# A change to a kernel

A Trainium2 kernel in raw Bass. Each change is traced through the code before it is run; then its result is given, and at the end why.

## The inputs

From the reference program:

~~~python
kernel_name = 'mk_vit_tower_d2_tok_img768_r4_172b73'
~~~

The reference program's inputs, by name, type and shape:

~~~text
x: float32 [128, 3, 64, 64]
L0_tok_ln_gamma: float32 [3840]
L0_tok_ln_beta: float32 [3840]
L0_tok_W: float32 [192, 3840]
L0_tok_b: float32 [192]
L0_attn_w_qkv: float32 [576, 192]
L0_attn_b_qkv: float32 [576]
L0_attn_w_proj: float32 [192, 192]
L0_attn_b_proj: float32 [192]
L0_ffn_gate_w: float32 [192, 4]
L0_ffn_gate_b: float32 [4]
L0_ffn_gate_center: float32 [4]
L0_ffn_w1: float32 [4, 192, 768]
L0_ffn_b1: float32 [4, 768]
L0_ffn_w2: float32 [4, 768, 192]
L0_ffn_b2: float32 [4, 192]
L1_attn_w_key: float32 [512, 192]
L1_attn_w_value: float32 [512, 192]
L1_attn_w_query: float32 [512, 192]
L1_attn_w_gate: float32 [8, 192]
L1_attn_w_out: float32 [192, 512]
L1_ffn_w_fc: float32 [192, 6144]
L1_ffn_w_proj: float32 [6144, 192]
L1_ffn_w_gate: float32 [192, 8]
~~~

## The kernel

This version passes the check below. Parts that the changes do not touch are left out, as marked.

~~~python
from contextlib import ExitStack
import concourse.bass as bass
from concourse import mybir
F32 = mybir.dt.float32
BF16 = mybir.dt.bfloat16
I32 = mybir.dt.int32
I16 = mybir.dt.int16
U32 = mybir.dt.uint32
ALU = mybir.AluOpType
ACT = mybir.ActivationFunctionType
AX = mybir.AxisListType
IMGS, CH, SIDE = 128, 3, 64
PATCH = 16
GRID = SIDE // PATCH
NTOK = GRID * GRID
TOKS = IMGS * NTOK
DIM = 192
# ... lines 18 to 22 left out
K1 = DIM - 128
# ... lines 24 to 30 left out
E0, E1 = 4, 8
HID = 768
HCH = HID // 128
UPW = HID + HID // 2
TILES0 = (TOKS + E0 * 127) // 128
TILES1 = (2 * TOKS + E1 * 127) // 128
NH1, DK1 = 8, 64
C_ID, C_TRI, C_ONE = 0, 128, 256
C_PA, C_PB, C_KE, C_KO = 384, 385, 386, 387
C_DEC, C_SEL = 388, 404
# ... lines 41 to 45 left out
C_END = C_SEG + E0 * 16 + E1 * 32
# ... lines 47 to 49 left out
TOK_ROWS = (0, 3, 1, 2)
SUM_AT = {"y0": 0, "y3": 6, "m2": 2, "y1": 4, "y2": 0}
TURN_AT = {0: 6, 3: 6, 1: 4, 2: 0}
# ... lines 53 to 64 left out
def build(nc, x_strips, x_blocks, tok_w, tok_w_un, tok_gb, tok_b, consts, qkv_w, qkv_b, proj_w, proj_b,
          gate0_w, gate0_b, ffn0_a, ffn0_b, ffn0_2, ffn0_b2, lin_q, lin_kT, lin_vT, lin_oT, lin_gT,
          gate1_w, ffn1_a, ffn1_b, ffn1_2, rows0, rows1, made0, made1, out):
    with ExitStack() as ctx:
        def sb(name, shape, dt=F32):
            return ctx.enter_context(nc.sbuf_tensor(name, shape, dt))
        sems = {}
        def sem(name):
            if name not in sems:
                sems[name] = ctx.enter_context(nc.semaphore(name))
            return sems[name]
        cst = sb("cst", [128, C_END])
        h = sb("h", [128, NTOK, DIM])
        xn = sb("xn", [128, NTOK, DIM])
        xT0 = sb("xT0", [128, TOKS])
        xT1 = sb("xT1", [128, TOKS])
        arena = sb("arena", [128, 33024])
        stat = sb("stat", [128, 512])
        def view(off, shape, dt=F32, parts=slice(0, 128)):
            words = 1
            for n in shape:
                words *= n
            if dt in (BF16, I16):
                words //= 2
            v = arena[parts, off:off + words]
            if dt != F32:
                v = v.bitcast(dt)
            if len(shape) == 2:
                v = v.rearrange("p (a b) -> p a b", a=shape[0])
            if len(shape) == 3:
                v = v.rearrange("p (a b c) -> p a b c", a=shape[0], b=shape[1])
            if len(shape) == 4:
                v = v.rearrange("p (a b c d) -> p a b c d", a=shape[0], b=shape[1], c=shape[2])
            return v
        ident = cst[:, C_ID:C_ID + 128]
        ones = cst[:, C_ONE:C_ONE + 128]
        mask_a, mask_b = cst[:, C_PA:C_PA + 1], cst[:, C_PB:C_PB + 1]
        mask_ke, mask_ko = cst[:, C_KE:C_KE + 1], cst[:, C_KO:C_KO + 1]
        at = 0
# ... lines 104 to 127 left out
        wpT0 = sb("wpT0", [128, DIM], BF16)
        wpT1 = sb("wpT1", [K1 + 3, DIM], BF16)
# ... lines 130 to 136 stand in the diff
        F1 = dict(n=1, E=E1, sel=2, tiles=TILES1, rows=K1, w1a=ffn1_a, w1b=ffn1_b, w2=view(0, [E1 * HCH * DIM]),
                  seg=C_SEG + E0 * 16, src=rows1, made=made1)
        F0 = dict(n=0, E=E0, sel=1, tiles=TILES0, rows=K1 + 1, w1a=ffn0_a, w1b=ffn0_b, w2=view(f0_at, [E0 * HCH * DIM]),
# ... lines 140 to 142 left out
        w_up = view(up_at, [6, UPW])
        assert up_at + 6 * UPW <= 33024
        b1_rows = sb("b1_rows", [E0 * HCH, 128])
        b1_all = sb("b1_all", [128, E0 * HCH])
# ... lines 147 to 152 stand in the diff
        iota_bf = sb("iota_bf", [128, 128], BF16)
        te_i = sb("te_i", [1, 4, 40], I32)
        pk = sb("pk", [128, 2, NTOK])
        xnf = xn[:].rearrange("p a b -> p (a b)")
# ... lines 157 to 162 left out
        at = E1 * HCH * DIM
        wqn = view(at, [4, DIM]); at += 4 * DIM
        wkT0 = view(at, [512]); at += 512
        wkT1 = view(at, [512]); at += 512
        wvT0 = view(at, [512]); at += 512
        wvT1 = view(at, [512]); at += 512
        woT = view(at, [4, DIM]); at += 4 * DIM
        wgT0 = view(at, [8]); at += 8
        wgT1 = view(at, [8]); at += 8
        wgx0 = view(at, [8, 16]); at += 128
        wgx1 = view(at, [8, 16]); at += 128
        k0bd = view(at, [4, 32]); at += 128
        v0bd = view(at, [4, 32]); at += 128
        A0 = view(at, [128]); at += 128
        A1 = view(at, [128]); at += 128
# ... lines 178 to 183 stand in the diff
            for k in (0, 2, 4):
                step(k, k, 0)
# ... lines 186 to 196 left out
            return xT1[:, 512:512 + per * F["tiles"]].bitcast(BF16).rearrange("p (c a k) -> p c a k", c=per, a=2)
# ... lines 198 to 202 left out
        S = view(12288, [16, HEADS * 16])
# ... lines 204 to 215 left out
        ps = ctx.enter_context(nc.psum_tensor("ps", [128, 8, 512], F32))
# ... lines 217 to 229 left out
            return sum_ps(f"y{t // GRID}", t % GRID)
        def of_row(x, i):
# ... lines 232 to 237 stand in the diff
        def _(sp):
            def weights_in(b):
# ... lines 240 to 264 left out
            for tile, part, row, n in QKV_TILES:
                sp.dma_start(wnat[part:part + n, tile, :], qkv_w[row:row + n, :]).then_inc(sem("wnat_in"), 16)
                col = 128 * tile + part
                sp.dma_start(wT1[K1:K1 + 1, col:col + n], qkv_b[:, row:row + n]).then_inc(sem("bias_in"), 16)
            for c in range(2):
                sp.dma_start(wnat[0:96, 5 + c, :], proj_w[96 * c:96 * c + 96, :]).then_inc(sem("wnat_in"), 16)
            for c in range(2):
                sp.dma_start(proj_b_col[:, c:c + 1], proj_b[:, 96 * c:96 * c + 96].rearrange("o a -> a o")).then_inc(sem("bias_in"), 16)
            sp.dma_start(b1_rows[:], ffn0_b[K1:K1 + 1, :].rearrange("o (a b) -> (o a) b", b=128)).then_inc(sem("bias_in"), 16)
            sp.dma_start(gate_w0[0][:], gate0_w[0:128, :]).then_inc(sem("gate_in"), 16)
            sp.dma_start(gate_w1[0][:], gate0_w[128:DIM + 1, :]).then_inc(sem("gate_in"), 16)
            sp.dma_start(gate_c[K1:K1 + 1, :], gate0_b).then_inc(sem("gate_in"), 16)
            sp.dma_start(gate_w0[1][:], gate1_w[0:128, :]).then_inc(sem("gate_in"), 16)
# ... lines 278 to 285 stand in the diff
                n = F["n"]
                sp.wait_ge(sem(f"tiles_ready{n}"), 1)
                for k in range(F["tiles"]):
# ... lines 289 to 293 left out
                    for half in range(2):
                        sp.dma_start(w_up[64 * half:64 * half + 64, u, HID:UPW],
                                     F["w1b"][0:K1, bass.ds(e + half * (HID // 2), HID // 2)]).then_inc(sem(f"up_in{u}"), 16)
# ... lines 297 to 299 left out
                    sp.wait_ge(sem(f"y_st{n}{u}"), 16 * ((F["tiles"] + 2 - u) // 3))
# ... lines 301 to 325 left out
            def link(ins):
                steps[0] += 1
                ins.then_inc(sem("pool_step"), 1)
                pool.wait_ge(sem("pool_step"), steps[0])
# ... lines 330 to 374 left out
        def _(act):
            steps = [0]
            def link(ins):
                steps[0] += 1
                ins.then_inc(sem("act_step"), 1)
                act.wait_ge(sem("act_step"), steps[0])
# ... lines 381 to 387 left out
            for n, (P, b) in enumerate(TRIPLES + [(None, 0), (None, 1)]):
                if n >= 4:
                    act.wait_ge(sem("beta_added"), n - 3)
                for c in range(3):
                    src, col = (w_un[:, 3 * b + c, :], 54 + 3 * b + c) if P is None else (w_sh[:, w_chunk(P, b) + c, :], 30 + w_chunk(P, b) + c)
# ... lines 393 to 395 left out
            act.activation(tok_bc[:], ps[:, 4:6, 0:DIM], ACT.Copy).then_inc(sem("tok_bc_ready"), 1)
            def norms(stage, i):
# ... lines 398 to 407 stand in the diff
            def turned(n):
                i = TOK_ROWS[n]
                act.wait_ge(sem("xT_ps"), n + 1)
                for x, rws, off in ((xT0, slice(0, 128), 0), (xT1, slice(0, K1), 1)):
                    if n < 3 or off == 0:
                        act.activation(of_row(x[rws], i), ps[rws, TURN_AT[i] + off, :].rearrange("p (j b) -> p b j", j=4),
                                       ACT.Copy).then_inc(sem(f"xT{off}_ready"), 1)
# ... lines 415 to 424 left out
            act.activation(wT0[:, 512:576], ps[:, 7, 0:64], ACT.Copy)
            act.activation(wT1[0:K1, 0:512], ps[0:K1, 2, :], ACT.Copy)
# ... lines 427 to 436 stand in the diff
                parts = slice(0, 64) if mt == 2 else slice(0, 128)
                src = qk_ps(n, parts)
                if mt == 1:
                    src = src.rearrange("p (a m t) -> p a m t", m=2, t=4)
# ... lines 441 to 472 left out
            values(2, 4)
# ... lines 474 to 480 stand in the diff
            Sh = Ee[:, 1536:3072]
            link(act.activation(Sh, Sh, ACT.Identity, bias=stat[:, 10:11], scale=stat[:, 504:505]))
            act.activation(dist[:, 1536:3072], Sh, ACT.Relu, bias=stat[:, 505:506]).then_inc(sem("lev_act"), 1)
            act.wait_ge(sem("lev_act"), 1)
            v_rows = v_sb.rearrange("p t (h d) -> p (t h) d", h=HEADS)
            def on_diagonal(j, part):
                act.wait_ge(sem("r_ready"), 1)
                b = part_of[part][1]
                act.activation(vbd[:, b, j, :], v_rows[:, b], ACT.Copy, scale=stat[:, 244 + j:245 + j]).then_inc(sem("v_act"), 1)
# ... lines 490 to 518 left out
            thirds(1)
# ... lines 520 to 525 stand in the diff
                                     bias=stat[:, 10:11], scale=stat[:, 504:505])
            link(ins)
            act.activation(aq[:, 8:16].rearrange("p a b -> p (a b)"), o1[:, 8:16].rearrange("p a b -> p (a b)"), ACT.Relu,
                           bias=stat[:, 505:506]).then_inc(sem("aq_act"), 1)
            for tq in range(4):
                act.wait_ge(sem("aqT_ps"), tq + 1)
                act.activation(turned_to(aqT1[0:K1], tq), turned_from(ps[0:K1, 6 + tq % 2, :].bitcast(BF16)[:, 0:512]),
                               ACT.Copy).then_inc(sem("aq_act"), 1)
# ... lines 534 to 538 left out
            def gelus(F):
# ... lines 540 to 557 left out
                act.wait_ge(sem(f"rows_out{n}"), 64)
# ... lines 559 to 579 stand in the diff
            act.activation(A0.rearrange("p (c s) -> p c s", c=4), blocks(slice(0, 128), 0), ACT.Copy)
# ... lines 581 to 612 stand in the diff
                pe.wait_ge(sem("mm_diag"), n + 1)
                pe.matmul(ps[:, bank, 384:386], ones[0:2, :], stat[0:2, 4:6], start=True, stop=True).then_inc(sem("mm_ps"), 1)
# ... lines 615 to 644 left out
            for n, (name, strip, P) in enumerate((("y0", 1, 1), ("y3", 3, 0), ("m2", 2, 2), ("y1", 1, 0), ("y2", 3, 1))):
# ... lines 646 to 653 left out
                for b in COLS:
                    if n >= 3 and b in (-1, 0):
                        pe.wait_ge(sem("x_less"), 2 * (n - 3) + 1 + (b == 0))
                    if (name, b) == ("m2", 1):
# ... lines 658 to 660 left out
                        pe.matmul(ps[:, 4, 0:DIM], ones, sum_g[:, 0, :], start=True, stop=True)
                        pe.matmul(ps[:, 5, 0:DIM], ones, sum_b[:, 0, :], start=True, stop=False)
# ... lines 663 to 671 stand in the diff
                        pe.wait_ge(sem("wfq_ready"), 1)
                        turned_weights(0, slice(0, 128))
                    for c, j in columns(b):
                        w = w_row[:, 3 * (b + 1) + c, :] if P == 2 else w_of(P, b, c)
                        mm = part(name, j, strip, slice(0, 128), w, b, c)
                mm.then_inc(sem("tok_ps"), 1)
            pe.wait_ge(sem("m2_out"), 1)
            turned_weights(1, slice(128, DIM)).then_inc(sem("wT_ps"), 1)
# ... lines 680 to 687 left out
                pe.wait_ge(sem("xT0_ready"), g + 1)
                pe.wait_ge(sem("xT1_ready"), g + 1)
# ... lines 690 to 707 left out
            def scores(g):
# ... lines 709 to 714 left out
                for tl in range(4):
                    for j in range(4):
                        col = 128 * (4 * g + tl) + 32 * j
                        for chunk in range(2):
                            for r in range(4 if chunk == 0 else 2):
                                rows = slice(32 * r, 32 * r + 32)
# ... lines 721 to 723 left out
                                mm = pe.matmul(o.rearrange("p a s m -> p s a m"), (q1 if chunk else q0)[rows, col:col + 32],
                                               (kk1 if chunk else kk0)[rows, col // 32, :].rearrange("p (s a m) -> p s a m", s=2, a=2),
                                               start=True, stop=True, skip_group_check=True)
# ... lines 727 to 734 stand in the diff
            for g in range(4):
# ... lines 736 to 744 left out
            for c in range(2):
                pe.transpose(psb[3][:, 96 * c:96 * c + 96], wp_bf[:, c, 0:128], identb[0:96, 0:96])
                pe.transpose(psb[3][0:K1, DIM + 96 * c:DIM + 96 * c + 96], wp_bf[:, c, 128:DIM], identb[0:96, 0:96])
# ... lines 748 to 753 stand in the diff
                pe.wait_ge(sem("wTr_ready"), tq + 1)
                pe.wait_ge(sem("v_act"), 12 if tq < 2 else 16)
                o = o_of(tq)
                for hd in range(HEADS):
                    for tt in range(4):
                        T = 4 * tq + tt
# ... lines 760 to 765 stand in the diff
            for tq in range(4):
# ... lines 767 to 770 left out
                for j in range(4):
                    mm = pe.transpose(psb[6 + tq % 2][0:K1, 128 * j:128 * j + 128], aq[:, 4 * tq + j, 128:DIM], identb)
                mm.then_inc(sem("aqT_ps"), 1)
# ... lines 774 to 779 left out
            for t in range(NTOK):
                o = ps[:, t // 2, DIM * (t % 2):DIM * (t % 2) + DIM]
                pe.matmul(o, a0[:, :, t], wpT0[:], start=True, stop=False)
                mm = pe.matmul(o, a1[:, :, t], wpT1[:], start=False, stop=True)
                if t % 2:
                    mm.then_inc(sem("p_ps"), 1)
# ... lines 786 to 812 stand in the diff
                pe.matmul(ps[:, 5, 0:cols], cst[:, C_TRI:C_TRI + 128], oh, start=True, stop=True)
                pe.matmul(ps[:, 6, 0:cols], ones, oh, start=True, stop=True).then_inc(sem("rank_ps"), 1)
                pe.wait_ge(sem("hot"), n + 1)
                for c in range(16 * F["sel"]):
                    mm = pe.matmul(ps[:, 7, 0:2 * F["tiles"]], place[:, c, :], in_tile(F)[:, c].rearrange("p a k -> p (a k)"),
                                   start=(c == 0), stop=(c == 16 * F["sel"] - 1))
                mm.then_inc(sem("inverse_ps"), 1)
            def experts(F):
# ... lines 821 to 878 left out
                pe.wait_ge(sem(f"ffn_in{n}"), 16 if n == 0 else 16 * E1 // 2)
                pairs_of(pe, N, step)
# ... lines 881 to 910 stand in the diff
            for c in range(4):
                mm = pe.matmul(ps[32 * c:32 * c + 32, 7, 0:DIM], v0bd[:, c, :], woT[:, c, :], start=True, stop=True)
            mm.then_inc(sem("lin_ab"), 1)
            pe.wait_ge(sem("lin_a"), 1)
            for half in range(2):
                for n in range(2):
                    tb = 2 * half + n
                    pe.matmul(ps[:, 2 + tb, :], A0, xT0[:, 512 * tb:512 * tb + 512], start=True, stop=False)
                for n in range(2):
# ... lines 920 to 931 stand in the diff
        def _(dve):
            steps = [0]
            def link(ins):
                steps[0] += 1
                ins.then_inc(sem("dve_step"), 1)
                dve.wait_ge(sem("dve_step"), steps[0])
# ... lines 938 to 944 left out
            def layer_norm(i):
# ... lines 946 to 957 left out
                dve.scalar_tensor_tensor(stat[:, 480 + 4 * i:484 + 4 * i], mv[:, :, 0], -1.0, y, ALU.mult,
                                         ALU.mult).then_inc(sem("near_xn"), 1)
# ... lines 960 to 962 left out
                ins.then_inc(sem("xn_ready"), 1)
            st = stat[:, 288:384].rearrange("p (a b) -> p a b", a=NTOK)
            def ln_stats(start, end):
                for t in range(start, end):
                    ins = dve.bn_stats(st[:, t], h[:, t, :])
# ... lines 968 to 1001 stand in the diff
                    continue
                dve.wait_ge(sem("wg_scaled"), n + 1)
                rows = slice(64, 128) if P == 0 else slice(0, 64)
# ... lines 1005 to 1127 left out
            def keys(g, mt):
# ... lines 1129 to 1134 left out
                dve.tensor_scalar(of_keys(kk, 1, i), src, mask_ko[parts], None, ALU.mult).then_inc(sem("k_dve"), 1)
            keys(0, 2)
            keys(1, 2)
            dve.wait_ge(sem("xT_ps"), 4)
            i = TOK_ROWS[3]
            dve.tensor_copy(of_row(xT1[0:K1], i), ps[0:K1, TURN_AT[i] + 1, :].rearrange("p (j b) -> p b j", j=4)
                            ).then_inc(sem("xT1_ready"), 1)
            for g in (2, 3):
                keys(g, 1)
                keys(g, 2)
            dve.wait_ge(sem("gate_in"), 80)
            dve.tensor_tensor(gate_w1[0][K1:K1 + 1, :], gate_w1[0][K1:K1 + 1, :], gate_c[K1:K1 + 1, :],
                              ALU.subtract).then_inc(sem("gate_bias"), 1)
            dve.wait_ge(sem("cst_in"), 16)
            dve.tensor_copy(iota_bf[:], cst[:, C_IOTA128:C_IOTA128 + 128])
            link(dve.tensor_scalar(stat[:, 268:270], cst[:, C_TILE:C_TILE + 2], K1 + 1.0, cst[:, C_P:C_P + 1], ALU.add, ALU.is_le))
            dve.tensor_scalar(stat[:, 268:270], stat[:, 268:270], -1.0, None, ALU.mult)
            dve.tensor_scalar(stat[:, 510:512].bitcast(I32), cst[:, C_PA:C_PA + 2], 2139095040.0, None, ALU.mult)
# ... lines 1153 to 1268 left out
            level_scalars(1, stat[:, 240:242], 2, 4, 3)
            for tq in range(2):
# ... lines 1271 to 1276 stand in the diff
            link(dve.tensor_scalar(stat[:, 14:15], from_top, -1.0, ROUND, ALU.mult, ALU.subtract))
            link(dve.tensor_scalar(row, ps[r3, 4, DIM:2 * DIM], stat[r3, 14:15], None, ALU.mult))
# ... lines 1279 to 1286 left out
            dve.tensor_scalar(pbc[:, 0, :], ps[:, 4, 0:DIM], scale, -1.0, ALU.mult, ALU.mult).then_inc(sem("wp_ready"), 1)
# ... lines 1288 to 1303 left out
            for c in range(2):
                half = flat(pp[:, 8 * c:8 * c + 8])
                if c == 0:
                    link(dve.tensor_scalar(half, half, inv, ROUND, ALU.mult, ALU.add))
                    link(dve.tensor_scalar(half, half, stat[:, 14:15], ROUND, ALU.min, ALU.subtract))
# ... lines 1309 to 1315 stand in the diff
                link(dve.tensor_reduce(most, p, AX.X, ALU.max))
# ... lines 1317 to 1321 left out
            def route(F):
                n, E, sel, N = F["n"], F["E"], F["sel"], F["tiles"]
                cols, per = E * 16 * sel, 16 * sel
                lg = rt[:, 0:16 * E].rearrange("p (t e) -> p t e", e=E)
                ex = rt[:, 128:128 + 16 * E].rearrange("p (t e) -> p t e", e=E)
# ... lines 1327 to 1340 stand in the diff
                    link(dve.tensor_reduce(a16, lg, AX.X, ALU.max))
                    dve.tensor_tensor(ex, lg, a16.unsqueeze(2).to_broadcast(wide), ALU.subtract).then_inc(sem("soft_in"), 1)
# ... lines 1343 to 1407 left out
            def copies(F):
# ... lines 1409 to 1434 left out
                for k in range(4):
# ... lines 1436 to 1460 stand in the diff
                for half in range(2):
                    r = slice(64 * half, 64 * half + 64)
                    ins = dve.tensor_copy(bd[r, :, 16 * half:16 * half + 16], ps[r, 4 + n, :].rearrange("p (c s) -> p c s", c=4)[:, :, 0:16])
                ins.then_inc(sem("lin_bd"), 1)
# ... lines 1465 to 1491 stand in the diff
                for t in range(NTOK):
# ... lines 1493 to 1566 left out
def kernel(**inputs):
# ... lines 1568 to 1571 left out
    args = {n: nc.dram_tensor(n, a.shape, F32, kind="ExternalInput").ap() for n, a in arrays.items()}
    args["out"] = nc.dram_tensor("out", (IMGS, NTOK, DIM), F32, kind="ExternalOutput").ap()
    for n, tiles in enumerate((TILES0, TILES1)):
        args[f"rows{n}"] = nc.dram_tensor(f"rows{n}", (TOKS, DIM), F32).ap()
        args[f"made{n}"] = nc.dram_tensor(f"made{n}", ((n + 1) * TOKS + 128 * tiles, DIM), F32).ap()
# ... lines 1577 to 1579 left out
~~~

## The check

Each version is built for the chip and then run in the instruction-level simulator with its race detector on. The run must end, and the outputs must be finite and agree with the reference within bounds. A version can fail by a data race, a semaphore race, a deadlock, NaN or inf, wrong values, a read of memory that it has not written, or a refusal by the build. The simulator fills memory that was never written with NaN and refuses most reads of bytes that still belong to an earlier tile.

## Change 1, to the kernel above

~~~diff
--- before.py
+++ after.py
@@ -130,7 +130,6 @@
         proj_b_col = sb("proj_b_col", [96, 2])
         wrow = sb("wrow", [96, 2, 3, 128])
         low = sb("low", [128, 7, DIM])
-        lgT = low.rearrange("p a b -> p (a b)")[:, 0:512]
         identb_sb = sb("identb", [128, 128], BF16)
         pbc = sb("pbc", [128, 2, DIM])
         f0_at = 21504
@@ -147,6 +146,8 @@
         gate_w0 = [sb("gate0_w0", [128, E0]), sb("gate1_w0", [128, E1])]
         gate_w1 = [sb("gate0_w1", [K1 + 1, E0]), sb("gate1_w1", [K1, E1])]
         gate_c = sb("gate_c", [K1 + 1, E0])
+        gate_neg = [[sb(f"gate{n}_neg{c}", [rows, E]) for c, rows in enumerate((128, K1))] for n, E in enumerate((E0, E1))]
+        gate_b = sb("gate_b", [128, E0])
         rt = sb("rt", [128, 1664])
         from_i = sb("from_i", [128, 40], I32)
         to_i = sb("to_i", [128, 40], I32)
@@ -178,6 +179,8 @@
         Bo = view(at, [DIM]); at += DIM
         PT = view(at, [TOKS]); at += TOKS
         ltmp = view(at, [64]); at += 64
+        first0 = view(at, [NTOK]); at += NTOK
+        first1 = view(at, [NTOK]); at += NTOK
         assert at <= f0_at
         def pairs_of(eng, tiles, step):
             rounds = (tiles - 11) // 6
@@ -232,6 +235,21 @@
             return x.rearrange("p (b t) -> p b t", t=NTOK)[:, :, 4 * i:4 * i + 4]
         def of_keys(kk, which, i):
             return kk.rearrange("p a (s m t) -> p a s m t", s=2, m=2)[:, :, which, :, 4 * i:4 * i + 4]
+        def turn_bank(stage, i):
+            return 2 * (i % 2) + (2 if stage == 3 else 0)
+        def xT1_half(stage, i):
+            r = 64 * (i % 2) if stage == 2 else 0
+            return xT1[r:r + K1, 512 * i:512 * i + 512]
+        def lin_ps(t):
+            return ps[:, (6, 7, 0)[t // 2 % 3], DIM * (t % 2):DIM * (t % 2) + DIM]
+        def gate_ps(n):
+            at = 432 + 8 * n
+            if n == 2:
+                return ps[:, 4, 456:456 + E0]
+            E = (E0, E1)[n]
+            return ps[:, 4, at:at + E], ps[0:K1, 4, at + E:at + 2 * E]
+        def lg_of(n, E):
+            return ps[:, (4, 1)[n], 0:NTOK * E].rearrange("p (t e) -> p t e", e=E)
         def qk_ps(n, parts):
             return ps[parts, QK_BANKS[n % 4], :]
         @block.sync
@@ -278,8 +296,7 @@
             sp.dma_start(gate_w1[1][:], gate1_w[128:DIM, :]).then_inc(sem("gate_in"), 16)
             def rows_out(F):
                 for i in range(4):
-                    sp.wait_ge(sem("xn_ready"), 4 * (1 + 2 * F["n"]) + i + 1)
-                    sp.wait_ge(sem("xn_act"), 4 * (1 + 2 * F["n"]) + i + 1)
+                    sp.wait_ge(sem("xn_act"), 4 * (1 + F["n"]) + i + 1)
                     sp.dma_start(F["src"].rearrange("(b t) c -> b t c", t=NTOK)[:, 4 * i:4 * i + 4, :],
                                  xn[:, 4 * i:4 * i + 4, :]).then_inc(sem(f"rows_out{F['n']}"), 16)
             def up_weights(F):
@@ -398,10 +415,12 @@
                 for t in (4 * i + 2, 4 * i + 3):
                     ins = act.activation(xn[:, t, :], h[:, t, :], ACT.Identity, bias=stat[:, 480 + t:481 + t], scale=stat[:, 464 + t:465 + t])
                 ins.then_inc(sem("xn_act"), 1)
-            def all_norms(stage):
-                act.wait_ge(sem("near_xn"), 4 + 2 * stage)
+            def all_norms(n):
+                act.wait_ge(sem("near_xn"), 5 + 2 * n)
                 for i in range(4):
-                    norms(stage, i)
+                    for t in range(4 * i, 4 * i + 4):
+                        ins = act.activation(xn[:, t, :], h[:, t, :], ACT.Identity, bias=stat[:, 480 + t:481 + t], scale=stat[:, 464 + t:465 + t])
+                    ins.then_inc(sem("xn_act"), 1)
             def first_norms(n):
                 act.wait_ge(sem("near_xn"), n + 1)
                 norms(0, TOK_ROWS[n])
@@ -427,10 +446,10 @@
             act.activation(wT1[0:K1, 512:576], ps[0:K1, 3, 0:64], ACT.Copy).then_inc(sem("wT_ready"), 1)
             def transposed(stage):
                 for i in range(4):
+                    bank = turn_bank(stage, i)
                     act.wait_ge(sem("xT_ps"), 4 * stage + i + 1)
-                    act.activation(xT0[:].rearrange("p (b t) -> p b t", t=NTOK)[:, :, 4 * i:4 * i + 4],
-                                   ps[:, 2 * (i % 2), :].rearrange("p (j b) -> p b j", j=4),
-                                   ACT.Copy).then_inc(sem("xT0_ready"), 1)
+                    act.activation(xT0[:, 512 * i:512 * i + 512], ps[:, bank, :], ACT.Copy).then_inc(sem("xT0_ready"), 1)
+                    act.activation(xT1_half(stage, i), ps[0:K1, bank + 1, :], ACT.Copy).then_inc(sem("xT1_ready"), 1)
             def queries(g, mt):
                 n, i = 3 * g + mt, QK_ROWS[g]
                 act.wait_ge(sem("qkv_ps"), n + 1)
@@ -474,7 +493,11 @@
             act.wait_ge(sem("wrow_in"), 1)
             for c in range(2):
                 for x, col in ((0, 69 + 16 + c), (1, 96 + c), (2, 98 + c)):
-                    ins = act.activation(wrow[:, c, x, :], ones[0:96, :], ACT.Copy, scale=stat[0:96, col:col + 1])
+                    act.activation(wrow[:, c, x, :], ones[0:96, :], ACT.Copy, scale=stat[0:96, col:col + 1])
+            act.wait_ge(sem("gate_in"), 80)
+            for n in range(2):
+                act.activation(gate_neg[n][0][:], gate_w0[n][:], ACT.Copy, scale=-1 / DIM)
+                ins = act.activation(gate_neg[n][1][:], gate_w1[n][0:K1], ACT.Copy, scale=-1 / DIM)
             ins.then_inc(sem("wproj_ready"), 1)
             act.wait_ge(sem("scalars"), 1)
             part_of = [(slice(1536 * x, 1536 * x + 1536), slice(96 * x, 96 * x + 96)) for x in range(2)]
@@ -520,6 +543,12 @@
             on_diagonal(3, 0)
             for j in range(4):
                 on_diagonal(j, 1)
+            act.wait_ge(sem("wp_ps"), 1)
+            for n in range(2):
+                g0, g1 = gate_ps(n)
+                act.activation(gate_w0[n][:], g0, ACT.Copy)
+                act.activation(gate_w1[n][0:K1], g1, ACT.Copy)
+            act.activation(gate_b[:], gate_ps(2), ACT.Copy).then_inc(sem("gate_out"), 1)
             act.wait_ge(sem("scalars"), 2)
             for tq in range(2, 4):
                 ins = act.activation(o1_of(tq), o_of(tq).rearrange("p (h j d) -> p h j d", h=HEADS, j=4), ACT.Identity,
@@ -559,21 +588,14 @@
                 act.wait_ge(sem(f"tiles_ready{n}"), 1)
                 pairs_of(act, N, step)
                 tile(N - 1, (N - 1) % 6)
-            def logits_out(F):
-                n, E = F["n"], F["E"]
-                act.wait_ge(sem("lgT_set"), 1)
-                act.wait_ge(sem("lgT_ps"), n + 1)
-                for i in range(2, 4):
-                    ins = act.activation(lgT[32 * i:32 * i + E, :], ps[32 * i:32 * i + E, 4, :], ACT.Copy)
-                ins.then_inc(sem("lgT_ready"), 1)
-            all_norms(1)
             transposed(1)
-            logits_out(F0)
+            all_norms(0)
             gelus(F0)
-            all_norms(2)
             transposed(2)
-            act.wait_ge(sem("gate_logit"), 1)
-            act.activation(stat[:, 501:502], stat[:, 500:501], ACT.Exp, scale=-1.0).then_inc(sem("gate_exp"), 1)
+            act.wait_ge(sem("near_xn"), 6)
+            for t in range(NTOK // 2):
+                ins = act.activation(h[:, t, :], h[:, t, :], ACT.Identity, bias=stat[:, 480 + t:481 + t], scale=stat[:, 448 + t:449 + t])
+            ins.then_inc(sem("h_plus"), 1)
             act.wait_ge(sem("lin_ab"), 1)
             def blocks(rws, bank):
                 return ps[rws, bank, :].rearrange("p (c s) -> p c s", c=4)[:, :, 0:32]
@@ -581,32 +603,53 @@
             for n in range(2):
                 ins = act.activation(A1[64 * n:64 * n + 64].rearrange("p (c s) -> p c s", c=4), blocks(slice(0, K1), 1), ACT.Copy)
             ins.then_inc(sem("lin_a"), 1)
-            all_norms(3)
+            act.wait_ge(sem("gate_logit"), 1)
+            act.activation(stat[:, 501:502], stat[:, 500:501], ACT.Exp, scale=-1.0).then_inc(sem("gate_exp"), 1)
             transposed(3)
-            logits_out(F1)
             act.wait_ge(sem("soft_in"), 1)
             act.activation(rt[:, 128:256], rt[:, 128:256], ACT.Exp).then_inc(sem("soft_exp"), 1)
+            all_norms(1)
             gelus(F1)
         @block.tensor
         def _(pe):
             def keep_clock(count):
                 for _ in range(count):
                     pe.transpose(ps[:, 7, 0:128], ones, ident)
-            def transposes(stage, i):
-                pe.wait_ge(sem("xn_ready"), 4 * stage + i + 1)
-                pe.wait_ge(sem("xn_act"), 4 * stage + i + 1)
-                bank, row = 2 * (i % 2), i
-                if stage == 0:
-                    row = TOK_ROWS[i]
-                    bank = TURN_AT[row]
-                if i >= 2 if stage else i == 1:
-                    pe.wait_ge(sem("xT0_ready"), 4 * stage + i - 1 if stage else 1)
-                    pe.wait_ge(sem("xT1_ready"), 4 * stage + i - 1 if stage else 1)
+            def transposes(i):
+                pe.wait_ge(sem("xn_ready"), i + 1)
+                pe.wait_ge(sem("xn_act"), i + 1)
+                row = TOK_ROWS[i]
+                bank = TURN_AT[row]
+                if i == 1:
+                    pe.wait_ge(sem("xT0_ready"), 1)
+                    pe.wait_ge(sem("xT1_ready"), 1)
                 for j in range(4):
                     pe.transpose(ps[:, bank, 128 * j:128 * j + 128], xn[:, 4 * row + j, 0:128], ident)
                 for j in range(4):
                     mm = pe.transpose(ps[0:K1, bank + 1, 128 * j:128 * j + 128], xn[:, 4 * row + j, 128:DIM], ident)
                 mm.then_inc(sem("xT_ps"), 1)
+            def turn_rows(stage, i, ready):
+                pe.wait_ge(sem("h_row"), ready)
+                if i >= 2:
+                    pe.wait_ge(sem("xT0_ready"), 4 * stage + i - 1)
+                    pe.wait_ge(sem("xT1_ready"), 4 * stage + i - 1)
+                bank = turn_bank(stage, i)
+                for j in range(4):
+                    pe.transpose(ps[:, bank, 128 * j:128 * j + 128], h[:, 4 * i + j, 0:128], ident)
+                for j in range(4):
+                    mm = pe.transpose(ps[0:K1, bank + 1, 128 * j:128 * j + 128], h[:, 4 * i + j, 128:DIM], ident)
+                mm.then_inc(sem("xT_ps"), 1)
+            def logits(F, i):
+                n = F["n"]
+                pe.wait_ge(sem("xT0_ready"), 4 * (1 + 2 * n) + i + 1)
+                pe.wait_ge(sem("xT1_ready"), 4 * (1 + 2 * n) + i + 1)
+                lg = lg_of(n, F["E"])
+                for t in range(4 * i, 4 * i + 4):
+                    cols = slice(128 * t, 128 * t + 128)
+                    pe.matmul(lg[:, t, :], xT0[:, cols], gate_w0[n][:], start=True, stop=False, skip_group_check=True)
+                    mm = pe.matmul(lg[:, t, :], xT1[0:K1, cols], gate_w1[n][0:K1], start=False, stop=True, skip_group_check=True)
+                if i == 3:
+                    mm.then_inc(sem("lg_ps"), 1)
             def spread(n, bank, turn_bank):
                 pe.wait_ge(sem("mm_ready"), n + 1)
                 pe.transpose(ps[0:2, turn_bank, 384:512], stat[:, 0:2], ident).then_inc(sem("mmT_ps"), 1)
@@ -663,9 +706,9 @@
                         pe.matmul(ps[:, 5, 0:DIM], ones[0:1, :], tok_b_row[:], start=False, stop=True).then_inc(sem("tok_bc_ps"), 1)
                     if (name, b) == ("y2", 1):
                         pe.wait_ge(sem("tok_out"), 8)
-                        transposes(0, 0)
+                        transposes(0)
                     if (name, b) == ("y2", 0):
-                        transposes(0, 1)
+                        transposes(1)
                     if (name, b) == ("y2", 2):
                         pe.wait_ge(sem("xT0_ready"), 2)
                         pe.wait_ge(sem("xT1_ready"), 2)
@@ -727,8 +770,8 @@
                 mm.then_inc(sem("s_ps"), 1)
             qk(0)
             qk(1)
-            transposes(0, 2)
-            transposes(0, 3)
+            transposes(2)
+            transposes(3)
             qk(2)
             qk(3)
             values(0, 2)
@@ -748,6 +791,13 @@
             for c in range(2):
                 for n, o in enumerate((ps[:, 4, 0:DIM], ps[:, 4, DIM:2 * DIM], ps[:, 3, DIM:2 * DIM])):
                     pe.matmul(o[:, 96 * c:96 * c + 96], wrow[:, c, n, :], ident[0:96, 0:96], start=True, stop=True)
+            pe.wait_ge(sem("gate_bias"), 1)
+            for n in range(2):
+                for x, (o, rows, w) in enumerate(zip(gate_ps(n), (128, K1), (gate_w0[n], gate_w1[n]))):
+                    pe.matmul(o, ident[0:rows, 0:rows], w[0:rows], start=True, stop=False, skip_group_check=True)
+                    pe.matmul(o, ones[:, 0:rows], gate_neg[n][0][:], start=False, stop=False, skip_group_check=True)
+                    pe.matmul(o, ones[0:K1, 0:rows], gate_neg[n][1][:], start=False, stop=True, skip_group_check=True)
+            pe.matmul(gate_ps(2), ones[K1:K1 + 1, :], gate_w1[0][K1:K1 + 1, :], start=True, stop=True)
             pe.transpose(ps[:, 4, 400:400 + E0 * HCH], b1_rows[:], ident[0:E0 * HCH, 0:E0 * HCH]).then_inc(sem("wp_ps"), 1)
             pe.wait_ge(sem("v_act"), 8)
             for tq in range(4):
@@ -760,6 +810,7 @@
                         mm = pe.matmul(o[32 * tt:32 * tt + 32, 64 * hd:64 * hd + 64], wTr[:, T * HEADS + SLOT_OF[hd], :],
                                        vbd[:, T * HEADS + hd].rearrange("p j d -> p (j d)"), start=True, stop=True, skip_group_check=True)
                 mm.then_inc(sem("o_ps"), 1)
+            pe.wait_ge(sem("gate_out"), 1)
             spread(1, 4, 3)
             pe.wait_ge(sem("aq_ready"), 1)
             pe.wait_ge(sem("aq_act"), 1)
@@ -786,27 +837,6 @@
             spread(2, 6, 7)
             def router(F):
                 n, E = F["n"], F["E"]
-                pe.wait_ge(sem("gate_in"), 80)
-                if n == 0:
-                    pe.wait_ge(sem("gate_bias"), 1)
-                x0 = xT0[:].rearrange("p (b t) -> p b t", t=NTOK)
-                x1 = xT1[0:F["rows"]].rearrange("p (b t) -> p b t", t=NTOK)
-                pe.wait_ge(sem("near_xn"), 4 * n + 5)
-                keep_clock(18)
-                for i in range(4):
-                    transposes(1 + 2 * n, i)
-                for c, (x, w) in enumerate(((x0, gate_w0[n]), (x1, gate_w1[n]))):
-                    for i in range(4):
-                        if c == 0:
-                            pe.wait_ge(sem("xT0_ready"), 4 * (1 + 2 * n) + i + 1)
-                            pe.wait_ge(sem("xT1_ready"), 4 * (1 + 2 * n) + i + 1)
-                        mm = pe.matmul(ps[32 * i:32 * i + E, 4, :], w[:], x[:, :, 4 * i:4 * i + 4].rearrange("p b t -> p t b"),
-                                       start=(c == 0), stop=(c == 1), skip_group_check=True)
-                mm.then_inc(sem("lgT_ps"), 1)
-                pe.wait_ge(sem("lgT_ready"), 2 * n + 2)
-                for u in range(4):
-                    mm = pe.transpose(ps[:, 5, 128 * u:128 * u + 128], lgT[:, 128 * u:128 * u + 128], ident)
-                mm.then_inc(sem("rt_ps"), 1)
                 pe.wait_ge(sem("chosen"), n + 1)
                 cols = E * 16 * F["sel"]
                 oh = rt[:, 512:512 + cols]
@@ -881,30 +911,43 @@
                 e2 = expert_of(N - 1)
                 rest((N - 1) % 6)
                 down(N - 1, (N - 1) % 6, e2)
+            pe.wait_ge(sem("scalars"), 3)
+            keep_clock(18)
+            turn_rows(1, 0, 1)
+            turn_rows(1, 1, 1)
+            logits(F0, 0)
+            logits(F0, 1)
+            turn_rows(1, 2, 2)
+            turn_rows(1, 3, 2)
+            logits(F0, 2)
+            logits(F0, 3)
             router(F0)
             experts(F0)
-            pe.wait_ge(sem("near_xn"), 7)
-            keep_clock(18)
+            last = TILES0 - 1
+            pe.wait_ge(sem(f"y_st0{last % 3}"), 16 * (last // 3 + 1))
+            keep_clock(16)
             for i in range(4):
-                transposes(2, i)
+                turn_rows(2, i, 3 + i)
+            pe.wait_ge(sem("near_xn"), 6)
+            pe.matmul(ps[:, 6, 384:416], ones[0:1, :], stat[0:1, 464:496], start=True, stop=True).then_inc(sem("first_ps"), 1)
             pe.wait_ge(sem("xT0_ready"), 12)
             pe.wait_ge(sem("xT1_ready"), 12)
             pe.wait_ge(sem("lin_in"), 128)
             pe.wait_ge(sem("lin_set"), 1)
+            pe.wait_ge(sem("first_x"), 1)
             for bank, w0, w1 in ((4, wkT0, wkT1), (5, wvT0, wvT1)):
                 for c in range(4):
-                    o = ps[:, bank, 128 * c:128 * c + 128]
-                    pe.matmul(o, w0[:, 128 * c:128 * c + 128], xT0[:, 0:128], start=True, stop=False)
-                    mm = pe.matmul(o, w1[:, 128 * c:128 * c + 128], xT1[:, 0:128], start=False, stop=True)
+                    o = ps[:, bank, 128 * c:128 * c + NTOK]
+                    pe.matmul(o, w0[:, 128 * c:128 * c + 128], first0, start=True, stop=False)
+                    mm = pe.matmul(o, w1[0:K1, 128 * c:128 * c + 128], first1[0:K1], start=False, stop=True)
                 mm.then_inc(sem("lin_kv"), 1)
-            pe.matmul(ps[:, 6, 0:128], wgx0.rearrange("p a b -> p (a b)"), xT0[:, 0:128], start=True, stop=False)
-            pe.matmul(ps[:, 6, 0:128], wgx1.rearrange("p a b -> p (a b)"), xT1[:, 0:128], start=False,
+            pe.matmul(ps[:, 6, 0:NTOK], wgx0.rearrange("p a b -> p (a b)"), first0, start=True, stop=False)
+            pe.matmul(ps[:, 6, 0:NTOK], wgx1[0:K1].rearrange("p a b -> p (a b)"), first1[0:K1], start=False,
                       stop=True).then_inc(sem("lin_kv"), 1)
             pe.wait_ge(sem("lin_bd"), 1)
-            bd = k0bd.rearrange("p c s -> p (c s)")
             for cols, rws, bank in ((slice(0, 128), slice(0, 128), 0), (slice(128, DIM), slice(0, K1), 1)):
                 for c in range(4):
-                    mm = pe.matmul(ps[rws, bank, 96 * c:96 * c + 128], wqn[:, c, cols], bd, start=True, stop=True,
+                    mm = pe.matmul(ps[rws, bank, 128 * c:128 * c + 32], wqn[:, c, cols], k0bd[:, c, :], start=True, stop=True,
                                    skip_group_check=True)
             mm.then_inc(sem("lin_ab"), 1)
             pe.wait_ge(sem("lin_bd"), 2)
@@ -920,12 +963,27 @@
                     tb, rws = 2 * half + n, slice(64 * n, 64 * n + 64)
                     pe.matmul(ps[:, 2 + tb, :], A1[rws], xT1[rws, 512 * tb:512 * tb + 512], start=False,
                               stop=True).then_inc(sem("lin_s"), 1)
+            def out_products(i):
+                pe.wait_ge(sem("lin_p"), i + 1)
+                for t in range(4 * i, 4 * i + 4):
+                    if t >= 6 and t % 2 == 0:
+                        pe.wait_ge(sem("h_row"), 6 + t // 2 - 2)
+                    mm = pe.matmul(lin_ps(t), PT[:, 128 * t:128 * t + 128], Bo, start=True, stop=True)
+                    if t % 2:
+                        mm.then_inc(sem("lin_o"), 1)
+            out_products(0)
+            out_products(1)
+            turn_rows(3, 0, 8)
+            out_products(2)
             pe.wait_ge(sem("lin_p"), 4)
-            pt = PT.rearrange("p (b t) -> p b t", t=NTOK)
-            for t in range(NTOK):
-                mm = pe.matmul(ps[:, (6 + t // 2) % 8, DIM * (t % 2):DIM * (t % 2) + DIM], pt[:, :, t], Bo, start=True, stop=True)
-                if t % 2:
-                    mm.then_inc(sem("lin_o"), 1)
+            turn_rows(3, 1, 10)
+            logits(F1, 0)
+            out_products(3)
+            turn_rows(3, 2, 12)
+            logits(F1, 1)
+            turn_rows(3, 3, 14)
+            logits(F1, 2)
+            logits(F1, 3)
             router(F1)
             experts(F1)
         @block.vector
@@ -968,34 +1026,16 @@
                 return ins
             def layer_norms(ins):
                 mv = stat[:, 384:416].rearrange("p (a b) -> p a b", a=NTOK)
-                ve, a, b, y = (stat[:, 416 + 16 * n:432 + 16 * n] for n in range(4))
+                ve, a, y = (stat[:, x:x + 16] for x in (416, 432, 464))
+                b = stat[:, 448:464]
                 link(ins)
                 for t in range(NTOK):
                     ins = dve.bn_aggr(mv[:, t], st[:, t])
-                    if t == 0:
-                        ins.then_inc(sem("near_xn"), 1)
                 link(ins)
                 link(dve.tensor_scalar(ve, mv[:, :, 1], LN_EPS, None, ALU.add))
                 rsqrt(y, ve, a, b)
+                dve.tensor_scalar(stat[:, 448:464], y, 1.0, None, ALU.add)
                 dve.scalar_tensor_tensor(stat[:, 480:496], mv[:, :, 0], -1.0, y, ALU.mult, ALU.mult).then_inc(sem("near_xn"), 1)
-                for i in range(4):
-                    for t in (4 * i, 4 * i + 1):
-                        ins = dve.tensor_scalar(xn[:, t, :], h[:, t, :], mv[:, t, 0:1], y[:, t:t + 1], ALU.subtract, ALU.mult)
-                    ins.then_inc(sem("xn_ready"), 1)
-            def transposed(stage):
-                for i in range(4):
-                    dve.wait_ge(sem("xT_ps"), 4 * stage + i + 1)
-                    if stage == 2:
-                        for n in range(2):
-                            x1 = xT1[64 * n:64 * n + 64].rearrange("p (m n b t) -> p m n b t", m=2, n=2, t=NTOK)
-                            for m in range(2):
-                                src = ps[0:K1, 2 * (i % 2) + 1, :].rearrange("p (j m n b) -> p m n b j", j=4, m=2, n=2)
-                                ins = dve.tensor_copy(x1[:, m, n, :, 4 * i:4 * i + 4], src[:, m, n])
-                        ins.then_inc(sem("xT1_ready"), 1)
-                        continue
-                    dve.tensor_copy(xT1[0:K1].rearrange("p (b t) -> p b t", t=NTOK)[:, :, 4 * i:4 * i + 4],
-                                    ps[0:K1, 2 * (i % 2) + 1, :].rearrange("p (j b) -> p b j", j=4)
-                                    ).then_inc(sem("xT1_ready"), 1)
             dve.wait_ge(sem("gb_in"), 16)
             for n, (P, b) in enumerate(TRIPLES):
                 if not inner(b):
@@ -1271,6 +1311,7 @@
                 ins = dve.tensor_scalar(o1_of(tq), o_of(tq).rearrange("p (h j d) -> p h j d", h=HEADS, j=4), ninv, ROUND, ALU.mult, ALU.add)
             link(ins)
             dve.tensor_scalar(flat(aq[:, 0:8]), flat(o1[:, 0:8]), from_top, 0.0, ALU.add, ALU.max).then_inc(sem("aq_ready"), 1)
+            dve.wait_ge(sem("gate_out"), 1)
             r3 = slice(K1, K1 + 3)
             row, top = pbc[r3, 1, :], low[r3, 0, 0:96].bitcast(BF16)
             dve.wait_ge(sem("wp_ps"), 1)
@@ -1309,7 +1350,8 @@
                 else:
                     dve.wait_ge(sem("pp_act"), 1)
                 hs = flat(h[:, 8 * c:8 * c + 8, :])
-                link(dve.scalar_tensor_tensor(hs, half, scale, hs, ALU.mult, ALU.add))
+                dve.scalar_tensor_tensor(hs, half, scale, hs, ALU.mult, ALU.add).then_inc(sem("h_row"), 1)
+                dve.wait_ge(sem("h_row"), c + 1)
                 ins = ln_stats(8 * c, 8 * c + 8)
             def choose(oh, p, idx, most, ge, E):
                 iota = cst[:, C_IOTA:C_IOTA + E].unsqueeze(1).to_broadcast([128, NTOK, E])
@@ -1327,14 +1369,10 @@
                 ge = rt[:, 256:256 + 16 * E].rearrange("p (t e) -> p t e", e=E)
                 a16, b16, c16, d16 = (rt[:, 384 + 16 * x:400 + 16 * x] for x in range(4))
                 oh = rt[:, 512:512 + cols].rearrange("p (e s t) -> p e s t", e=E, s=sel)
-                dve.wait_ge(sem("lgT_ps"), n + 1)
-                for i in range(2):
-                    ins = dve.tensor_copy(lgT[32 * i:32 * i + E, :], ps[32 * i:32 * i + E, 4, :])
-                ins.then_inc(sem("lgT_ready"), 1)
-                dve.wait_ge(sem("rt_ps"), n + 1)
-                link(dve.tensor_copy(lg.rearrange("p (i u) e -> p i u e", i=4),
-                                     ps[:, 5, :].rearrange("p (u i e) -> p i u e", u=4, i=4)[:, :, :, 0:E]))
+                dve.wait_ge(sem("lg_ps"), n + 1)
+                link(dve.tensor_tensor(lg, lg_of(n, E), stat[:, 464:480].unsqueeze(2).to_broadcast([128, NTOK, E]), ALU.mult))
                 if n == 0:
+                    link(dve.tensor_tensor(lg, lg, gate_b[:].unsqueeze(1).to_broadcast([128, NTOK, E]), ALU.add))
                     choose(oh[:, :, 0, :], lg, a16, b16, ge, E)
                 else:
                     wide = [128, NTOK, E]
@@ -1436,25 +1474,46 @@
                     turned(k, k)
                 pairs_of(dve, N, step)
                 result(N - 1, (N - 1) % 6, (N - 1) // 6)
-            dve.memset(lgT, 0.0).then_inc(sem("lgT_set"), 1)
             layer_norms(ins)
-            transposed(1)
+            dve.wait_ge(sem("near_xn"), 5)
             route(F0)
             copies(F0)
             dve.wait_ge(sem("lin_in"), 128)
             dve.memset(k0bd, 0.0)
             dve.memset(v0bd, 0.0)
             dve.tensor_copy(wgx0, wgT0.unsqueeze(2).to_broadcast([128, 8, 16]))
-            for w in (wkT1, wvT1, wgx1):
-                dve.memset(w[K1:128], 0.0)
-            dve.tensor_copy(wgx1[0:K1], wgT1[0:K1].unsqueeze(2).to_broadcast([K1, 8, 16])).then_inc(sem("lin_set"), 1)
+            dve.tensor_copy(wgx1[0:K1], wgT1[0:K1].unsqueeze(2).to_broadcast([K1, 8, 16]))
+            mean = ltmp[:, 16:20]
+            link(dve.tensor_reduce(mean, wqn, AX.X, ALU.add))
+            link(dve.tensor_scalar(mean, mean, -1 / DIM, None, ALU.mult))
+            dve.tensor_tensor(wqn, wqn, mean.unsqueeze(2).to_broadcast([128, 4, DIM]), ALU.add).then_inc(sem("lin_set"), 1)
             for i in range(4):
                 dve.wait_ge(sem(f"back_{i}"), 16)
                 hs = h[:, 4 * i:4 * i + 4, :].rearrange("p a b -> p (a b)")
-                link(dve.tensor_tensor(hs, hs, xnf[:, 768 * i:768 * i + 768], ALU.add))
+                dve.tensor_tensor(hs, hs, xnf[:, 768 * i:768 * i + 768], ALU.add).then_inc(sem("h_row"), 1)
+            for i in range(4):
+                dve.wait_ge(sem("h_row"), 3 + i)
                 ins = ln_stats(4 * i, 4 * i + 4)
             layer_norms(ins)
-            transposed(2)
+            def plus_normed(start, end):
+                for t in range(start, end):
+                    ins = dve.tensor_scalar(h[:, t, :], h[:, t, :], stat[:, 448 + t:449 + t], stat[:, 480 + t:481 + t], ALU.mult, ALU.add)
+                ins.then_inc(sem("h_plus"), 1)
+            dve.wait_ge(sem("xT0_ready"), 12)
+            dve.wait_ge(sem("xT1_ready"), 12)
+            dve.wait_ge(sem("first_ps"), 1)
+            fy, fm = ps[:, 6, 384:400], ps[:, 6, 400:416]
+            dve.tensor_tensor(first0, xT0[:, 0::128], fy, ALU.mult)
+            for n in range(2):
+                r = slice(64 * n, 64 * n + 64)
+                def odd(x):
+                    return x.rearrange("p (m n j) -> p m n j", m=2, n=2)[:, :, n, :]
+                ins = dve.tensor_tensor(odd(first1[0:K1]), odd(xT1[r, 0::128]), odd(fy[r]), ALU.mult)
+            link(ins)
+            dve.tensor_tensor(first0, first0, fm, ALU.add)
+            dve.tensor_tensor(first1[0:K1], first1[0:K1], fm[0:K1], ALU.add).then_inc(sem("first_x"), 1)
+            dve.wait_ge(sem("near_xn"), 6)
+            plus_normed(8, 12)
             dve.wait_ge(sem("lin_set"), 1)
             for n, bd in enumerate((k0bd, v0bd)):
                 dve.wait_ge(sem("lin_kv"), n + 1)
@@ -1465,27 +1524,29 @@
             dve.wait_ge(sem("lin_kv"), 3)
             link(dve.tensor_tensor(ltmp[:, 0:16], ps[:, 6, 0:16], cst[:, C_SEL:C_SEL + 16], ALU.mult))
             dve.tensor_reduce(stat[:, 500:501], ltmp[:, 0:16], AX.X, ALU.add).then_inc(sem("gate_logit"), 1)
+            plus_normed(12, 16)
             dve.wait_ge(sem("gate_exp"), 1)
             link(dve.tensor_scalar(stat[:, 502:503], stat[:, 501:502], 1.0, None, ALU.add))
             link(dve.reciprocal(stat[:, 503:504], stat[:, 502:503]))
-            for g in range(4):
-                hs, xs4 = (a[:, 4 * g:4 * g + 4, :].rearrange("p a b -> p (a b)") for a in (h, xn))
-                ins = dve.tensor_tensor(hs, hs, xs4, ALU.add)
-            link(ins)
             dve.wait_ge(sem("lin_ab"), 2)
             link(dve.tensor_scalar(Bo, ps[:, 7, 0:DIM], stat[:, 503:504], None, ALU.mult))
-            dec = cst[:, C_DEC:C_DEC + NTOK].unsqueeze(1).to_broadcast([128, 32, NTOK])
             for tb in range(4):
                 dve.wait_ge(sem("lin_s"), tb + 1)
-                dve.tensor_tensor(PT[:, 512 * tb:512 * tb + 512].rearrange("p (b t) -> p b t", t=NTOK),
-                                  ps[:, 2 + tb, :].rearrange("p (b t) -> p b t", t=NTOK), dec, ALU.mult).then_inc(sem("lin_p"), 1)
+                dec = cst[:, C_DEC + 4 * tb:C_DEC + 4 * tb + 4].unsqueeze(2).to_broadcast([128, 4, 128])
+                dve.tensor_tensor(PT[:, 512 * tb:512 * tb + 512].rearrange("p (t b) -> p t b", t=4),
+                                  ps[:, 2 + tb, :].rearrange("p (t b) -> p t b", t=4), dec, ALU.mult).then_inc(sem("lin_p"), 1)
+            dve.wait_ge(sem("h_plus"), 3)
             for b in range(8):
                 dve.wait_ge(sem("lin_o"), b + 1)
-                hs = h[:, 2 * b:2 * b + 2, :].rearrange("p a b -> p (a b)")
-                link(dve.tensor_tensor(hs, ps[:, (6 + b) % 8, 0:2 * DIM], hs, ALU.add))
-                ins = ln_stats(2 * b, 2 * b + 2)
-            layer_norms(ins)
-            transposed(3)
+                for t in range(2 * b, 2 * b + 2):
+                    ins = dve.scalar_tensor_tensor(h[:, t, :], lin_ps(t), stat[:, 464 + t:465 + t], h[:, t, :], ALU.mult, ALU.add)
+                ins.then_inc(sem("h_row"), 1)
+                if b:
+                    dve.wait_ge(sem("h_row"), 6 + b)
+                    ln_stats(2 * b - 2, 2 * b)
+            dve.wait_ge(sem("h_row"), 14)
+            layer_norms(ln_stats(14, 16))
+            dve.wait_ge(sem("near_xn"), 7)
             route(F1)
             copies(F1)
             for s in range(2):
~~~

### Trace

1. Hunks in order.
   - `lgT` (in `low`) goes.
   - `gate_neg` and `gate_b` are added.
   - `first0` and `first1` join the arena.
   - Helpers `turn_bank`, `xT1_half`, `lin_ps`, `gate_ps`, `lg_of` appear.
   - SP `rows_out` waits on `xn_act` only.
   - ACT gets whole-tile `all_norms(n)`, both xT copies, gate centring and half of `h_plus`.
   - PE turns `h` rather than `xn`, with `logits` in banks 4 and 1, `first_ps`, narrower linear products, and `out_products` interleaved with `turn_rows(3)`.
   - DVE gets new `layer_norms`, `h_row` increments, centred `wqn`, `first_x`, `plus_normed` and (t b) layouts.

2. Space. The arena cursor starts at 8·6·192 = 9216. Adding 768, 4·512, 768, 16, 256, 256, 256, 192, 2048 and 64 gives 15888, and the two new views end at 15920, below 21504. The new SBUF tensors add about 112 bytes per partition.

3. `near_xn`. `layer_norm(i)` gives 4, and each `layer_norms` now gives one: 5, 6, 7. `all_norms(0)` waits 5, `all_norms(1)` waits 7, and the linear stage waits 6. `xn_act` is 4 after stage 0, then 8, then 12; SP waits 5..8 and 9..12. These agree.

4. Gate preparation. `gate_in` reaches 80 by five DMAs before ACT reads. PE waits for `wproj_ready` in lines left out, and for `gate_bias`. Columns of bank 4: products end at 384, the b1 transpose takes 400:424, and gates take 432:436, 436:440, 440:448, 448:456 and 456:460. Nothing overlaps. Groups run one after another, so each `start=True` clears only bits of finished groups. `ones[K1:K1+1]` and `gate_w1[0][K1:K1+1]` both start at partition 64, so the K=1 operands match.

5. Can ACT's read of bank 4 collide with PE or DVE? PE's later bank-4 writer is `spread(1, 4, 3)`, now behind `pe.wait_ge(sem("gate_out"), 1)`. DVE has the same wait before its bank-4 rows. Circularity: `gate_out` needs `wp_ps`, which PE issues before its `v_act` waits for 12 and 16; ACT's prior `on_diagonal` calls need `r_ready` from DVE. No printed line leads back. The in-place rewrite of `gate_w0` follows `wp_ps`, hence follows PE's reads.

6. Stage 1 turning. DVE gives `h_row` 1 after rows 0..7 and 2 after 8..15. `turn_rows(1,0,1)` and `(1,1,1)` read rows 0..7; the other two wait for 2. Banks are 0/1, 2/3, 0/1, 2/3; i=2 waits `xT0_ready` and `xT1_ready` at 5, which is ACT's i=0 copy. Were banks 0..3 and 7 still holding projection output? `pe.wait_ge(sem("scalars"), 3)` follows a maximum over the evacuated `pp`; the evacuation itself is in lines left out, and the printed scaling works from `pp`.

7. Logits. Column 512i+128j+b holds token 4i+j, so `cols = slice(128 * t, ...)` takes token t of every image. Centred weights give w·(h−mean); DVE multiplies by y at stat 464:480, then adds `gate_b` for n=0. `lg_ps` increments at i==3, twice in total, for waits 1 and 2. DVE overlays `in_tile` on xT1 only after `lg_ps`, so PE has finished reading.

8. End of experts 0. TILES0 = 2556//128 = 19, last = 18, and the wait is 16·7 on `y_st00`. Tiles 0,3,…,18 number seven, so this is the full total and partial DMA counts cannot satisfy it early. Then `h_row` 3..6 cover the four adds, matching `turn_rows(2, i, 3 + i)`.

9. Who overwrites h while it is turned? ACT's `h_plus` on rows 0..7 comes after `transposed(2)`, which waited `xT_ps` 12. DVE's `plus_normed(8, 12)` comes after `xT0_ready` 12. Every transpose has then completed. `h_plus` receives three increments, and DVE waits for all three before adding outputs and before rewriting stat.

10. First-image columns. `first_ps` puts y and −mean·y of image 0 in bank 6, 384:416. `xT1_half(2,i)` uses partition 64·(i%2); `odd` splits t as 8m+4n+j with n = i%2, so halves agree. Each DVE op has one PSUM input, which the Trainium skill's PSUM page permits. PE rewrites bank 6 only after `first_x`. The matmuls take K1 rows, so the removed memsets leave no unwritten operand.

11. Linear algebra. `wqn` is centred over DIM after `lin_in`, with links between the dependent ops, and PE waits `lin_set`. A then ignores the mean, and y is restored in `scalar_tensor_tensor(..., lin_ps(t), stat[:, 464 + t:465 + t], ...)`, with image on the partition. Stat 448 = y+1 makes h + normed(h). The blocks land at 128c, width 32, as `blocks` reads. Decay per t follows the (t b) layout.

12. Output products. Pair p uses bank 6, 7, 0 by p%3. Pair 3 waits `h_row` 7, which is DVE's b=0; pair 7 waits 11, which is b=4. `turn_rows(3,0,8)` writes banks 2/3 after `lin_p` 2 and needs b=0,1, issued in `out_products(0)`. `turn_rows(3,1,10)` writes 4/5 after `lin_p` 4 and needs four pairs, all issued. The next two need 12 and 14, that is six and eight pairs; both are issued. Bank 0's old A0 data was read before `lin_a`. Logits of F1 use bank 1, also read before `lin_a`. No collision and no cycle.

13. Statistics. DVE at b waits `h_row` 6+b and reads rows 2b−2, 2b−1, whose add gave 7+(b−1). The last wait, 14, precedes `ln_stats(14, 16)`. Router 1 then writes 5, 6, 7: bank 5 was read by ACT before `xT1_ready` 16, and 6/7 by DVE before 14.

14. ACT's final order: `gate_exp`, `transposed(3)`, `soft_in`, `all_norms(1)`. `soft_in` needs the logits, which need `transposed(3)`; SP's second `rows_out` feeds only later gathers. `gelus` waits `rows_out`. It advances.

15. Weighing. Nothing printed fails. The riskiest new access is turning raw `h` in banks 2..5 while DVE still adds outputs, closed by `pe.wait_ge(sem("lin_p"), 4)` and the `h_row` waits 8..14. What remains is unseen evacuation before `scalars` 3 and rounding that could flip a routing choice. The forecast is a pass.

Verdict before the run: it passes the check (chance of passing: 83 in 100).

### Result

The version failed with a data race.

~~~text
PsumBankConflict: PSUM bank conflict (core 0): PE WRITE(ps) and the earlier PE WRITE(ps) both use PSUM bank 4, partitions 0-31, and nothing orders them: the earlier instruction is PE instruction #804 and engine PE is only synchronized with PE instructions through #781. PSUM collision: two Tensor Engine matmuls from different row tiles (stationary operands at SBUF partitions 64 and 0, tiling mode 32x128) write the same PSUM bank quadrant (partitions 0-127 and 0-127) without ordering. The PE array runs different row tiles of one tiling mode concurrently; on trn2 this is NRT error 1004 (PSUM_COLLISION) at 4 or more fp32 columns per matmul and silently wrong sums at 1-2 columns.
Prior Instruction I-4091 :  PE Matmult out=[dt.float32@ps_set+2504:[[4096, 128], [1, 4]]] in=[dt.float32@gate0_w1_set+256:[[4, 1], [1, 4]], dt.float32@cst_set+59072:[[919, 1], [1, 128]]] start_tensor_calc=True stop_tensor_calc=True tile_size=(32, 128) tile_position=(64, 0) 
Current Instruction I-4092 :  PE Matmult out=[dt.float32@ps_set+2448:[[4096, 128], [1, 24]]] in=[dt.float32@cst_set:[[919, 24], [1, 24]], dt.float32@b1_rows_set:[[128, 24], [1, 128]]] start_tensor_calc=True stop_tensor_calc=True is_transpose=True tile_size=(32, 128) tile_position=(0, 0)  update:S[wp_ps]++1
~~~

## Trying a fix

The message names two Tensor writes into PSUM bank 4. Instruction I-4091 is `pe.matmul(gate_ps(2), ones[K1:K1 + 1, :], gate_w1[0][K1:K1 + 1, :], ...)`: its operands start at partition 64, so it runs in row tile (64, 0), and it writes columns 456:460. Instruction I-4092 is the `b1_rows` transpose, 24 rows from partition 0, so row tile (0, 0) of the same 32x128 mode, writing 400:424. The columns are disjoint, but the bank and quadrants are shared, and the Tensor engine has confirmed only its instructions through #781, while the earlier write is #804. The change set this off by putting the one-row matmul directly before the transpose. Step 4 checked only columns and operand starts. One repair is completion order between the two, which a semaphore on the matmul gives; it also covers the later two-row matmul of `spread(1, 4, 3)`. No other printed unordered pair was found.

~~~diff
--- before.py
+++ after.py
@@ -798,5 +798,6 @@
                     pe.matmul(o, ones[:, 0:rows], gate_neg[n][0][:], start=False, stop=False, skip_group_check=True)
                     pe.matmul(o, ones[0:K1, 0:rows], gate_neg[n][1][:], start=False, stop=True, skip_group_check=True)
-            pe.matmul(gate_ps(2), ones[K1:K1 + 1, :], gate_w1[0][K1:K1 + 1, :], start=True, stop=True)
+            pe.matmul(gate_ps(2), ones[K1:K1 + 1, :], gate_w1[0][K1:K1 + 1, :], start=True, stop=True).then_inc(sem("gate_b_ps"), 1)
+            pe.wait_ge(sem("gate_b_ps"), 1)
             pe.transpose(ps[:, 4, 400:400 + E0 * HCH], b1_rows[:], ident[0:E0 * HCH, 0:E0 * HCH]).then_inc(sem("wp_ps"), 1)
             pe.wait_ge(sem("v_act"), 8)
~~~

The transpose now starts only after the matmul from row tile (64, 0) has completed, so the two no longer meet in bank 4. The semaphore is raised once and depends on Tensor work already issued, so no cycle arises. It costs one semaphore. The new `wvT1` product and the later `A1[64:128]` product share bank 5 but are ordered through `lin_bd`. The main risk is a later fault that this early stop hid. Chance of passing: 73 in 100.

The patched version passed the check.

The run confirms that the wait on `gate_b_ps` orders the two writes and that nothing else failed the check; the patched version was not run on a chip. This cures the fault and keeps the whole change. It gives up the overlap of the bias matmul with the transpose. The cause says that step 4 "checked only columns and operand starts"; it also weighed the bits that "each `start=True` clears".

## Why change 1 failed

The rule comes from the Trainium skill's PSUM page: matmuls from different row tiles of one tiling mode may not write one bank and quadrant at the same time, and software must order them. Disjoint columns do not excuse them, and queue order is not such an order.

The transpose also stands in the starting kernel. There its neighbour was a 96-row matmul from partition 0, so no other row tile was beside it.

A chip would be harmed too: the page measured error 1004 at 4 or more fp32 columns, and these write 4 and 24. This kernel on a chip: not run.

The trace in hindsight. Step 4 went wrong. It noted that both operands "start at partition 64, so the K=1 operands match", and, just before that, "Nothing overlaps. Groups run one after another". It checked column ranges and `has_written` bits, which is no test for row tiles. It never turned partition 64 and one row into a row tile, nor compared that with the transpose printed next, whose `E0 * HCH` = 4·6 = 24 rows start at partition 0.

Step 5 asked about bank 4 between PE and the other engines, so the PE pair was missed there as well. Step 15 then ranked the turns of `h` as the riskiest access. Its "Nothing printed fails" was false, since the two conflicting writes are both printed. The recounted arena sum, tile count and `h_row` values of steps 2, 8 and 12 hold, and the patched version leaves all of them as they were.

To carry over. When a change adds or moves a matmul or transpose that uses only part of the 128 contraction rows, derive its row tile from the start partition and the row count. Compare it with every PE write to the same PSUM bank and quadrant that no wait on completion separates from it. Disjoint columns and PE queue order do not protect two different row tiles of one tiling mode.
